# A change to a kernel

A Trainium2 kernel in raw Bass. Each change is traced through the code before it is run; then its result is given, and at the end why.

## The inputs

From the reference program:

~~~python
kernel_name = 'mk_xattn_seq_d4_seqx_r8_46a64a'
~~~

The reference program's inputs, by name, type and shape:

~~~text
x: float32 [16, 128, 256]
ctx_2048: float32 [16, 128, 256]
mask_BxS2_ik0: int32 [16, 128]
mask_Bx1xSxS2_ff0: float32 [16, 1, 128, 128]
L0_xattn_q_w: float32 [256, 256]
L0_xattn_q_b: float32 [256]
L0_xattn_kv_w: float32 [256, 512]
L0_xattn_kv_b: float32 [512]
L0_xattn_out_w: float32 [256, 256]
L0_xattn_out_b: float32 [256]
L0_xattn_postnorm_w: float32 [256]
L0_xattn_mlp_w1: float32 [256, 1024]
L0_xattn_mlp_b1: float32 [1024]
L0_xattn_mlp_w2: float32 [1024, 256]
L0_xattn_mlp_b2: float32 [256]
L1_xattn_Wq: float32 [256, 256]
L1_xattn_bq: float32 [256]
L1_xattn_Wk: float32 [256, 64]
L1_xattn_bk: float32 [64]
L1_xattn_Wv: float32 [256, 64]
L1_xattn_bv: float32 [64]
L1_xattn_Wo: float32 [256, 256]
L1_xattn_bo: float32 [256]
L1_xattn_gamma: float32 [256]
L1_xattn_beta: float32 [256]
L2_xattn_Wq: float32 [16, 128]
L2_xattn_bq: float32 [16]
L2_xattn_Wk: float32 [16, 128]
L2_xattn_bk: float32 [16]
L2_xattn_Wv: float32 [128, 128]
L2_xattn_bv: float32 [128]
L3_xattn_w_q: float32 [256, 256]
L3_xattn_w_k: float32 [256, 256]
L3_xattn_w_v: float32 [256, 256]
L3_xattn_w_o: float32 [256, 256]
L3_xattn_alpha: float32 []
~~~

## The kernel

This version passes the check below. Parts that the changes do not touch are left out, as marked.

~~~python
from contextlib import ExitStack
import concourse.bass as bass
from concourse import mybir
F32 = mybir.dt.float32
BF16 = mybir.dt.bfloat16
I32 = mybir.dt.int32
ALU = mybir.AluOpType
ACT = mybir.ActivationFunctionType
AX_X = mybir.AxisListType.X
P = 128
B = 16
J = 2
UNITS = B // J
T = J * P
H = 256
KT = H // P
NH0, D0 = 16, 16
NH1, KV1, D1 = 32, 8, 8
G1 = NH1 // KV1
FF = 4 * H
MT = FF // P
D2 = 16
S0, S1 = 96, 72
MASK_ROW = S0
R0 = S0 + 1 + 3
R1 = S1 + 3
OUT_W = 32
MASKED = -1.0e30
LOWEST = -3.4028234e38
M0_COLS = 5
EPS = 1.0e-6
WEIGHTS, CONSTANTS = 25, 12
A_Q, A_K, A_V, A_S, A_M, A_ST, A_PV, A_OT, A_FT, A_OUT, A_TILES, A_NEXT = 0, 1, 3, 5, 21, 22, 30, 31, 42, 43, 44, 10
B_KV, B_NT, B_UP, B_DOWN, B_XT, B_Q, B_V, B_TILES = 0, 1, 2, 6, 7, 8, 9, 10
C_S, C_M, C_ST, C_PV, C_TR, C_FT, C_OUT, C_TILES, C_NEXT = 0, 16, 17, 25, 27, 41, 42, 44, 12
D_K, D_V, D_KK, D_VV, D_Q, D_S, D_PT, D_PV, D_XT, D_S3, D_PT3, D_OUT, D_TILES = 0, 1, 2, 3, 4, 5, 7, 9, 10, 11, 12, 13, 14
LOAD, FIRST, SECOND, THIRD = 0, 1, 2, 3
ROUND = [
    (THIRD, "d_load"), (FIRST, "a_residual"),
    (FIRST, "a_project", 0), (THIRD, "c_scores", 1, 1), (FIRST, "a_project", 1), (SECOND, "b_norm"), (THIRD, "c_scores", 1, 2),
    (FIRST, "a_project", 2), (THIRD, "c_scores", 1, 3), (FIRST, "a_values", 0), (THIRD, "c_split"), (FIRST, "a_values", 1),
    (SECOND, "b_up", 0), (THIRD, "c_maxima"), (FIRST, "a_stack"), (FIRST, "a_gather"),
    (SECOND, "b_up", 1), (SECOND, "b_up", 2), (SECOND, "b_up", 3),
    (THIRD, "c_weights", 0, 0), (SECOND, "b_down", 0), (THIRD, "c_weights", 0, 1), (SECOND, "b_down", 1),
    (THIRD, "c_weights", 0, 2), (SECOND, "b_down", 2), (THIRD, "c_weights", 0, 3), (SECOND, "b_down", 3), (SECOND, "b_add"),
    (THIRD, "c_attend", 0), (SECOND, "b_turn"), (THIRD, "c_turn", 0), (THIRD, "c_weights", 1, 0), (THIRD, "d_context"),
    (THIRD, "c_weights", 1, 1), (SECOND, "b_project"), (FIRST, "b_residual"), (THIRD, "c_weights", 1, 2),
    (THIRD, "c_weights", 1, 3), (FIRST, "a_scores", 0, 0), (THIRD, "c_attend", 1), (SECOND, "b_keep"), (THIRD, "c_turn", 1), (FIRST, "b_keys"),
    (FIRST, "a_scores", 0, 1), (SECOND, "b_stack"), (THIRD, "c_join"), (FIRST, "a_scores", 0, 2), (THIRD, "d_context_keys"), (THIRD, "c_out", 0), (THIRD, "c_out", 1),
    (SECOND, "c_residual"), (SECOND, "b_load"), (LOAD, "a_load"), (FIRST, "a_scores", 0, 3), (THIRD, "c_norm", 0),
    (FIRST, "a_scores", 1, 0), (THIRD, "d_context_values"), (THIRD, "c_norm", 1), (FIRST, "a_scores", 1, 1), (THIRD, "c_norm", 2), (FIRST, "a_scores", 1, 2),
    (FIRST, "a_scores", 1, 3), (THIRD, "d_query"), (THIRD, "d_scores", 0), (FIRST, "a_split"), (THIRD, "d_scores", 1), (FIRST, "a_maxima"),
    (SECOND, "c_scores", 0, 0), (THIRD, "d_turn", 0), (SECOND, "c_scores", 0, 1), (THIRD, "d_turn", 1),
    (SECOND, "c_scores", 0, 2), (THIRD, "d_attend"), (FIRST, "a_weights", 0, 0), (SECOND, "c_scores", 0, 3), (FIRST, "a_weights", 0, 1),
    (THIRD, "d_x"), (FIRST, "a_weights", 0, 2), (FIRST, "a_weights", 0, 3), (THIRD, "d_text_scores"), (SECOND, "c_scores", 1, 0),
    (FIRST, "a_attend", 0), (FIRST, "a_turn", 0), (FIRST, "a_weights", 1, 0), (FIRST, "a_weights", 1, 1), (THIRD, "d_text"),
    (FIRST, "a_weights", 1, 2), (FIRST, "a_weights", 1, 3), (THIRD, "d_output"), (FIRST, "a_attend", 1),
    (FIRST, "a_turn", 1), (FIRST, "a_join"), (FIRST, "a_out"), (FIRST, "a_norm"),
]
def build(nc, x, x_t, ctx, ctx_t, mask0, mask1, mask1_t, w, out):
    with ExitStack() as stack:
        def sb(name, shape, dt=F32):
            return stack.enter_context(nc.sbuf_tensor(name, shape, dt))
        def signal(name):
            return stack.enter_context(nc.semaphore(name))
        wq0, wk0, wv0, wo0 = (sb(n, [P, KT, H]) for n in ("wq0", "wk0", "wv0", "wo0"))
        w_up, w_down = sb("w_up", [P, KT, FF]), sb("w_down", [P, MT, H])
        wq1, wkv1, wo1 = sb("wq1", [P, KT, H]), sb("wkv1", [P, KT, P]), sb("wo1", [P, KT, H])
        wq2, wk2, wv2 = sb("wq2", [P, D2]), sb("wk2", [P, D2]), sb("wv2", [P, P])
        cols = sb("cols", [P, 20])
        bq0, bk0, norm_w = cols[:, 0:2], cols[:, 2:4], cols[:, 4:6]
        b_up, bq1_raw, bkv1 = cols[:, 6:14], cols[:, 14:16], cols[:, 16:17]
        bq2, bk2, alpha = cols[0:D2, 17:18], cols[0:D2, 18:19], cols[:, 19:20]
        bv0, bo0, b_down, bo1, gamma, beta = (sb(n, [P, H]) for n in ("bv0", "bo0", "b_down", "bo1", "gamma", "beta"))
        bv2 = sb("bv2", [P, P])
        ident, ident_bf = sb("ident", [P, P]), sb("ident_bf", [P, P], BF16)
        bq1 = sb("bq1", [P, KT])
        power = sb("power", [P, J])
        spare = sb("spare", [P, 1 + C_M])
# ... lines 80 to 130 left out
        bank = {s: [stack.enter_context(nc.psum_tensor(f"bank_{s}{n}", [P, 512], F32)) for n in range(2)] for s in "abcd"}
# ... lines 132 to 151 left out
        def before(eng, sem, value):
            if not isinstance(value, int) or value > 0:
                eng.wait_ge(sem, value)
        def wait_made(eng, s, u, n):
            eng.wait_ge(made[s], u * tiles_of[s] + n + 1)
        def wait_read(eng, s, u, n):
            eng.wait_ge(read[s][n % 2], u * (tiles_of[s] // 2) + n // 2 + 1)
        def wait_bank(pe, s, u, n):
            before(pe, read[s][n % 2], u * (tiles_of[s] // 2) + n // 2)
        def before_made(eng, s, u, n):
            before(eng, made[s], (u - 1) * tiles_of[s] + n + 1)
        def before_read(eng, s, u, n):
            before(eng, read[s][n % 2], (u - 1) * (tiles_of[s] // 2) + n // 2 + 1)
        def tile(s, n):
            return bank[s][n % 2]
        def each_round(eng, steps):
            def one(i):
                for lag, name, *args in ROUND:
                    if name in steps and not (isinstance(i, int) and not 0 <= i - lag < UNITS):
                        steps[name](i - lag, *args)
            for i in range(THIRD + 1):
                one(i)
            with eng.Fori(THIRD + 1, UNITS) as i:
                one(i)
            for i in range(UNITS, UNITS + THIRD):
                one(i)
        block = stack.enter_context(nc.Block())
        @block.sync
        def _(sp):
            pairs = [(wq0, "wq0"), (wk0, "wk0"), (wv0, "wv0"), (cols, "cols"), (bv0, "bv0"), (ident, "ident"), (wo0, "wo0"),
                     (bo0, "bo0"), (w_up, "w_up"), (w_down, "w_down"), (b_down, "b_down"), (wq1, "wq1"), (wkv1, "wkv1"),
                     (wo1, "wo1"), (bo1, "bo1"), (gamma, "gamma"), (beta, "beta"), (wq2, "wq2"), (wk2, "wk2"), (wv2, "wv2"),
                     (bv2, "bv2"), (wq3, "wq3"), (wk3, "wk3"), (wv3, "wv3"), (wo3, "wo3")]
            for dst, name in pairs:
                src = w[name]
                if len(src.shape) == 1:
                    src = src.rearrange("(o f) -> o f", o=1).broadcast_to([P, src.shape[0]])
                sp.dma_start(dst if dst.shape[0] == P and name.endswith('3') else dst[:], src).then_inc(s_weights, 16)
            sp.wait_ge(s_weights, 16 * WEIGHTS)
            sp.wait_ge(s_const, CONSTANTS)
            def a_load(u):
                before_made(sp, "b", u, B_KV)
                sp.dma_start(h_t[:, :, :, 0, :], ctx_t[u]).then_inc(s_ha, 16)
                sp.dma_start(h_t[:, :, :, 1, :], x_t[u]).then_inc(s_ha, 16)
                before(sp, s_resb, u)
                sp.dma_start(x_a[:], x[u]).then_inc(s_xa, 16)
                before(sp, s_mask_b, u)
                sp.dma_start(mask_i[:], mask0[u]).then_inc(s_mask_i, 16)
            def a_gather(u):
                before_made(sp, "a", u, A_ST + 7 + A_NEXT)
                sp.wait_ge(s_q0, 4 * u + 4)
                for p, block_at in ((0, 0), (1, 3), (2, 5)):
                    for t in range(KT):
                        r = D0 * block_at + 8 * t
                        sp.dma_start(q0s[r:r + 8], q0p[:, p, t, :]).then_inc(s_q0_gather, 16)
                sp.wait_ge(s_k0, 4 * u + 4)
                for p in range(3):
                    for t in range(KT):
                        r = D0 * p + 8 * t
                        sp.dma_start(k0s[r:r + 8], k0p[:, p, t, :]).then_inc(s_k0_gather, 16)
                sp.wait_ge(s_mask_b, u + 1)
                sp.dma_start(k0s[MASK_ROW:MASK_ROW + 1],
                             mask_b[:].rearrange("o j s p -> o (j s p)").unsqueeze(1).broadcast_to([1, NH0, 2 * T])).then_inc(s_k0_stack, 16)
                sp.wait_ge(s_q0_gather, 16 * (6 * u + 6))
# ... lines 216 to 219 left out
                sp.dma_start(k0s[5 * D0:6 * D0], k0s[0:D0]).then_inc(s_k0_stack, 16)
            def a_maxima(u):
                wait_read(sp, "a", u, A_M)
                sp.dma_start(q0s[MASK_ROW + 1:R0], m0t[:]).then_inc(s_m0_stack, 16)
            def b_load(u):
                before_made(sp, "c", u, C_PV + 1 + C_NEXT)
                sp.dma_start(m_l[:], mask1[u]).then_inc(s_masks1, 16)
                sp.dma_start(m_s[:], mask1_t[u]).then_inc(s_masks1, 16)
            def b_stack(u):
                before_made(sp, "c", u, C_ST + 7 + C_NEXT)
                sp.wait_ge(s_k1, 4 * u + 4)
# ... lines 231 to 241 left out
                for to in (3, 6):
                    sp.dma_start(q1s[D1 * to:D1 * (to + 3)], q1s[0:3 * D1]).then_inc(s_q1_stack, 16)
            def c_maxima(u):
                wait_read(sp, "c", u, C_M)
                sp.dma_start(q1s[S1:R1], m1t[:]).then_inc(s_m1_stack, 16)
            def d_load(u):
                before_made(sp, "d", u, D_VV)
                sp.dma_start(ctx_d[:], ctx[u]).then_inc(s_ctxd, 16)
                sp.dma_start(ctx_td[:], ctx_t[u]).then_inc(s_ctxd, 16)
            def d_output(u):
                wait_read(sp, "d", u, D_OUT)
                sp.dma_start(out[u], x3[:]).then_inc(s_out, 16)
# ... lines 254 to 257 left out
        def _(pe):
            def dense(dst, lhs, rhs):
                for t in range(KT):
                    mm = pe.matmul(dst, lhs(t), rhs(t), start=(t == 0), stop=(t == KT - 1))
                return mm
# ... lines 263 to 268 left out
            pe.wait_ge(s_fused_read, 2)
            def a_project(u, n):
                k = A_Q + n
                if n == 0:
# ... lines 273 to 276 left out
                        mm = dense(tile("a", k)[:, m * T:(m + 1) * T].rearrange("p (j q) -> p j q", j=J), lambda t: wq0[:, t, m * P:(m + 1) * P],
                                   lambda t: h_t[:, t, :, 1, :])
                else:
                    m = k - A_K
                    mm = dense(tile("a", k)[:, :], lambda t: wk0[:, t, m * P:(m + 1) * P], lambda t: h_t[:, t].rearrange("p j s q -> p (j s q)"))
                mm.then_inc(made["a"], 1)
            def a_values(u, j):
                wait_bank(pe, "a", u, A_V + j)
                for s in range(2):
                    mm = dense(tile("a", A_V + j)[:, s * H:(s + 1) * H], lambda t: h_t[:, t, j, s, :], lambda t: wv0[:, t, :])
                mm.then_inc(made["a"], 1)
            def b_keys(u):
                wait_bank(pe, "b", u, B_KV)
                dense(tile("b", B_KV)[:, 0:T].rearrange("p (j q) -> p j q", j=J), lambda t: wkv1[:, t, :], lambda t: h_t[:, t, :, 0, :]).then_inc(made["b"], 1)
            def a_scores(u, j, pair):
                if (j, pair) == (0, 0):
                    pe.wait_ge(s_q0_stack, 16 * (3 * u + 3))
                    pe.wait_ge(s_q0_gather, 16 * (6 * u + 6))
                    pe.wait_ge(s_k0_stack, 16 * (3 * u + 3))
                    pe.wait_ge(s_k0_gather, 16 * (6 * u + 6))
                for n in (2 * pair, 2 * pair + 1):
                    k = A_S + 8 * j + n
                    wait_bank(pe, "a", u, k)
                    for h in (2 * n, 2 * n + 1):
                        mm = pe.matmul(tile("a", k)[:, (h % 2) * 2 * P:(h % 2 + 1) * 2 * P], q0s[0:S0 + 1, h, j * P:(j + 1) * P],
                                       k0s[0:S0 + 1, h, j * 2 * P:(j + 1) * 2 * P], start=True, stop=True)
                    mm.then_inc(made["a"], 1)
            def a_maxima(u):
                pe.wait_ge(s_m0, 4 * u + 4)
                wait_bank(pe, "a", u, A_M)
                for j in range(J):
                    mm = pe.transpose(tile("a", A_M).bitcast(BF16)[0:M0_COLS * NH0, j * P:(j + 1) * P], m0p[:, j].rearrange("p c h -> p (c h)"), ident_bf[:])
                mm.then_inc(made["a"], 1)
            def a_weights(u, j, pair):
                if (j, pair) == (0, 0):
                    pe.wait_ge(s_m0_stack, 16 * (u + 1))
                s = pair // 2
                for g in (pair % 2 * 2, pair % 2 * 2 + 1):
                    k = A_ST + A_NEXT * j + 4 * s + g
                    wait_bank(pe, "a", u, k)
                    for h in range(4 * g, 4 * g + 4):
                        mm = pe.matmul(tile("a", k)[:, (h % 4) * P:(h % 4 + 1) * P], k0s[0:R0, h, (2 * j + s) * P:(2 * j + s + 1) * P],
                                       q0s[0:R0, h, j * P:(j + 1) * P], start=True, stop=True)
                    mm.then_inc(made["a"], 1)
            def a_attend(u, j):
                wait_read(pe, "a", u, A_ST + A_NEXT * j + 7)
                wait_bank(pe, "a", u, A_PV + A_NEXT * j)
                for g in range(4):
                    for s in range(2):
# ... lines 326 to 328 left out
                mm.then_inc(made["a"], 1)
            def a_turn(u, j):
                wait_read(pe, "a", u, A_PV + A_NEXT * j)
                wait_bank(pe, "a", u, A_OT + A_NEXT * j)
                for g in range(4):
                    mm = pe.transpose(tile("a", A_OT + A_NEXT * j)[:, g * P:(g + 1) * P], o0t[:, g * P:(g + 1) * P], ident[:])
                mm.then_inc(made["a"], 1)
            def a_join(u):
                wait_bank(pe, "a", u, A_FT)
                wait_read(pe, "a", u, A_OT + A_NEXT)
                for j in range(J):
                    for t in range(KT):
                        mm = pe.transpose(tile("a", A_FT)[:, t * T + j * P:t * T + (j + 1) * P], o0[:, j, t * P:(t + 1) * P], ident[:])
                mm.then_inc(made["a"], 1)
            def a_out(u):
                wait_read(pe, "a", u, A_FT)
                wait_bank(pe, "a", u, A_OUT)
                for j in range(J):
                    mm = dense(tile("a", A_OUT)[:, j * H:(j + 1) * H], lambda t: f0t[:, t, j * P:(j + 1) * P], lambda t: wo0[:, t, :])
                mm.then_inc(made["a"], 1)
            def b_norm(u):
                pe.wait_ge(s_rms, 5 * u + 5)
                wait_bank(pe, "b", u, B_NT)
                for j in range(J):
                    for t in range(KT):
                        mm = pe.transpose(tile("b", B_NT)[:, t * T + j * P:t * T + (j + 1) * P], y0n[:, j, t * P:(t + 1) * P], ident[:])
                mm.then_inc(made["b"], 1)
            def b_up(u, n):
                if n == 0:
                    wait_read(pe, "b", u, B_NT)
                wait_bank(pe, "b", u, B_UP + n)
                for m in (2 * n, 2 * n + 1):
                    mm = dense(tile("b", B_UP + n)[:, (m % 2) * T:(m % 2 + 1) * T], lambda t: w_up[:, t, m * P:(m + 1) * P], lambda t: n_t[:, t, :])
                mm.then_inc(made["b"], 1)
            def b_down_(u, n):
# ... lines 364 to 369 left out
                if n == 3:
                    mm.then_inc(made["b"], 1)
            def b_turn(u):
                wait_read(pe, "b", u, B_DOWN)
                wait_bank(pe, "b", u, B_XT)
                for j in range(J):
                    for t in range(KT):
                        mm = pe.transpose(tile("b", B_XT)[:, t * T + j * P:t * T + (j + 1) * P], x1[:, j, t * P:(t + 1) * P], ident[:])
                mm.then_inc(made["b"], 1)
            def b_project(u):
                wait_read(pe, "b", u, B_XT)
                wait_bank(pe, "b", u, B_Q)
                for m in range(KT):
                    mm = dense(tile("b", B_Q)[:, m * T:(m + 1) * T], lambda t: wq1[:, t, m * P:(m + 1) * P], lambda t: x1_t[:, t, :])
                mm.then_inc(made["b"], 1)
            def b_keep(u):
                wait_read(pe, "b", u, B_KV)
                wait_bank(pe, "b", u, B_V)
                for j in range(J):
                    mm = pe.transpose(tile("b", B_V)[:, j * P:(j + 1) * P], kv1f[:, j * P:(j + 1) * P], ident[:])
                mm.then_inc(made["b"], 1)
            def c_scores(u, j, pair):
                if (j, pair) == (0, 0):
                    pe.wait_ge(s_q1_stack, 16 * (2 * u + 2))
# ... lines 394 to 396 left out
                for kv in (2 * pair, 2 * pair + 1):
# ... lines 398 to 402 left out
                    mm.then_inc(made["c"], 1)
            def c_maxima(u):
                pe.wait_ge(s_m1, 5 * u + 5)
                wait_bank(pe, "c", u, C_M)
                for j in range(J):
                    mm = pe.transpose(tile("c", C_M).bitcast(BF16)[0:3 * NH1, j * P:(j + 1) * P], m1p[:, j].rearrange("p c h -> p (c h)"), ident_bf[:])
                mm.then_inc(made["c"], 1)
            def c_weights(u, j, pair):
                if (j, pair) == (0, 0):
                    pe.wait_ge(s_m1_stack, 16 * (u + 1))
                for kv in (2 * pair, 2 * pair + 1):
                    k = C_ST + C_NEXT * j + kv
                    wait_bank(pe, "c", u, k)
                    pe.matmul(tile("c", k)[:, :].rearrange("p (g q) -> p g q", g=G1), k1s[0:R1, kv, j * P:(j + 1) * P],
                              q1s[0:R1, kv * G1:(kv + 1) * G1, j * P:(j + 1) * P], start=True, stop=True).then_inc(made["c"], 1)
            def c_attend(u, j):
                if j == 0:
                    wait_read(pe, "b", u, B_V)
                pe.wait_ge(s_exp1, 16 * u + 8 * j + 8)
                for half in range(2):
# ... lines 423 to 428 left out
                    mm.then_inc(made["c"], 1)
            def c_turn(u, j):
                for half in range(2):
                    k = C_TR + C_NEXT * j + half
# ... lines 433 to 436 left out
                    mm.then_inc(made["c"], 1)
            def c_join(u):
                wait_bank(pe, "c", u, C_FT)
                wait_read(pe, "c", u, C_TR + C_NEXT + 1)
                for j in range(J):
                    for t in range(KT):
                        mm = pe.transpose(tile("c", C_FT)[:, t * T + j * P:t * T + (j + 1) * P], o1[:, j, t * P:(t + 1) * P], ident[:])
                mm.then_inc(made["c"], 1)
            def c_out(u, j):
                if j == 0:
                    wait_read(pe, "c", u, C_FT)
                wait_bank(pe, "c", u, C_OUT + j)
                dense(tile("c", C_OUT + j)[:, 0:H], lambda t: f1t[:, t, j * P:(j + 1) * P], lambda t: wo1[:, t, :]).then_inc(made["c"], 1)
# ... lines 450 to 458 left out
            def d_context_keys(u):
                wait_bank(pe, "d", u, D_KK)
                for m in range(KT):
                    mm = dense(tile("d", D_KK)[:, m * T:(m + 1) * T], lambda t: key3[:, t, m * P:(m + 1) * P], lambda t: ctx_td[:, t, :])
                mm.then_inc(made["d"], 1)
            def d_context_values(u):
                wait_bank(pe, "d", u, D_VV)
                for j in range(J):
                    mm = dense(tile("d", D_VV)[:, j * H:(j + 1) * H], lambda t: ctx_td[:, t, j * P:(j + 1) * P], lambda t: val3[:, t, :])
                mm.then_inc(made["d"], 1)
            def d_query(u):
                pe.wait_ge(s_x2, u + 1)
                wait_bank(pe, "d", u, D_Q)
                pe.matmul(tile("d", D_Q)[0:D2, :], wq2[:], x2[:].rearrange("p j n -> p (j n)"), start=True, stop=True).then_inc(made["d"], 1)
            def d_scores(u, j):
                wait_read(pe, "d", u, D_Q)
                wait_bank(pe, "d", u, D_S + j)
                for t in range(KT):
                    mm = pe.matmul(tile("d", D_S + j)[:, t * H:(t + 1) * H], q2[:, j, t * P:(t + 1) * P], k2[:, j, :], start=True, stop=True)
                mm.then_inc(made["d"], 1)
            def d_turn(u, j):
                pe.wait_ge(s_p2n, 2 * u + j + 1)
                wait_bank(pe, "d", u, D_PT + j)
                for m in range(KT):
                    for t in range(KT):
                        mm = pe.transpose(tile("d", D_PT + j)[:, m * H + t * P:m * H + (t + 1) * P], p2[:, j, t, m * P:(m + 1) * P], ident[:])
                mm.then_inc(made["d"], 1)
            def d_attend(u):
                wait_bank(pe, "d", u, D_PV)
                for j in range(J):
                    wait_read(pe, "d", u, D_PT + j)
                    for m in range(KT):
                        mm = pe.matmul(tile("d", D_PV)[:, j * H:(j + 1) * H], v2[:, j, m, :], p2t[:, j, m, :], start=(m == 0), stop=(m == KT - 1))
                mm.then_inc(made["d"], 1)
            def d_x(u):
                wait_read(pe, "d", u, D_PV)
                wait_bank(pe, "d", u, D_XT)
                for j in range(J):
                    for t in range(KT):
                        mm = pe.transpose(tile("d", D_XT)[:, t * T + j * P:t * T + (j + 1) * P], x3[:, j, t * P:(t + 1) * P], ident[:])
                mm.then_inc(made["d"], 1)
            def d_text_scores(u):
                wait_read(pe, "d", u, D_XT)
                wait_bank(pe, "d", u, D_S3)
                for j in range(J):
                    mm = dense(tile("d", D_S3)[:, j * P:(j + 1) * P], lambda t: x3_t[:, t, j * P:(j + 1) * P], lambda t: kk3[:, t, j * P:(j + 1) * P])
                mm.then_inc(made["d"], 1)
            def d_text(u):
                wait_read(pe, "d", u, D_S3)
                wait_bank(pe, "d", u, D_PT3)
                for j in range(J):
                    mm = pe.transpose(tile("d", D_PT3)[:, j * P:(j + 1) * P], p3[:, j, :], ident[:])
                mm.then_inc(made["d"], 1)
            def d_output(u):
                wait_read(pe, "d", u, D_PT3)
                wait_bank(pe, "d", u, D_OUT)
                for j in range(J):
                    mm = pe.matmul(tile("d", D_OUT)[:, j * H:(j + 1) * H], p3t[:, j, :], vv3[:, j, :], start=True, stop=True)
                mm.then_inc(made["d"], 1)
# ... lines 518 to 525 left out
        def _(act):
# ... lines 527 to 543 left out
            def b_keys(u):
                before(act, s_k1, 4 * u)
                before_made(act, "b", u, B_V)
                wait_made(act, "b", u, B_KV)
                act.activation(kv1f[:], tile("b", B_KV)[:, 0:T], ACT.Identity, bias=bkv1).then_inc(read["b"][B_KV % 2], 1)
            def a_weights(u, j, pair):
# ... lines 550 to 552 left out
                for g in (pair % 2 * 2, pair % 2 * 2 + 1):
                    k = A_ST + A_NEXT * j + 4 * s + g
                    wait_made(act, "a", u, k)
                    act.activation(p0[:, s, 4 * g:4 * g + 4, :].rearrange("p h q -> p (h q)"), tile("a", k)[:, :], ACT.Exp,
                                   scale=1.0 / D0).then_inc(read["a"][k % 2], 1)
            def a_attend(u, j):
                wait_made(act, "a", u, A_PV + A_NEXT * j)
                act.activation(o0t[:], tile("a", A_PV + A_NEXT * j)[:, :], ACT.Copy).then_inc(read["a"][(A_PV + A_NEXT * j) % 2], 1)
            def a_join(u):
                wait_made(act, "a", u, A_FT)
                act.activation(f0t.rearrange("p t q -> p (t q)"), tile("a", A_FT)[:, :], ACT.Copy).then_inc(read["a"][A_FT % 2], 1)
            def a_out(u):
                before(act, s_rms, 5 * u)
                before_made(act, "b", u, B_NT)
                wait_read(act, "a", u, A_OUT)
                for j in range(J):
                    act.activation(y0n[:, j, :], y0[:, j, :], ACT.Square, accum_out=ss0[:, j:j + 1]).then_inc(s_rms, 1)
            def b_norm(u):
                before_made(act, "b", u, B_UP + 3)
                wait_made(act, "b", u, B_NT)
                for t in range(KT):
                    ins = act.activation(n_t[:, t, :], tile("b", B_NT)[:, t * T:(t + 1) * T], ACT.Copy, scale=norm_w[:, t:t + 1])
                ins.then_inc(read["b"][B_NT % 2], 1)
            def b_up_(u, n):
                if n == 0:
                    wait_made(act, "a", u, A_PV + A_NEXT)
                wait_made(act, "b", u, B_UP + n)
                for m in (2 * n, 2 * n + 1):
                    ins = act.activation(up[:, m, :], tile("b", B_UP + n)[:, (m % 2) * T:(m % 2 + 1) * T], ACT.Gelu_apprx_tanh, bias=b_up[:, m:m + 1])
                ins.then_inc(read["b"][(B_UP + n) % 2], 1)
            def b_turn(u):
                wait_made(act, "b", u, B_XT)
                act.activation(x1_t[:].rearrange("p t q -> p (t q)"), tile("b", B_XT)[:, :], ACT.Copy).then_inc(read["b"][B_XT % 2], 1)
            def b_keep(u):
                before_made(act, "c", u, C_PV + 1 + C_NEXT)
                wait_made(act, "b", u, B_Q)
                for m in range(KT):
                    ins = act.activation(q1f[:, m, :], tile("b", B_Q)[:, m * T:(m + 1) * T], ACT.Identity, bias=bq1[:, m:m + 1], scale=float(D1) ** -0.5)
                ins.then_inc(read["b"][B_Q % 2], 1)
            def c_weights(u, j, pair):
                for kv in (2 * pair, 2 * pair + 1):
                    wait_read(act, "c", u, C_ST + C_NEXT * j + kv)
                    rows = p1[:, kv * G1:(kv + 1) * G1, :]
                    act.activation(rows, rows, ACT.Exp).then_inc(s_exp1, 1)
            def c_attend(u, j):
                for half in range(2):
                    k = C_PV + C_NEXT * j + half
                    wait_made(act, "c", u, k)
                    act.activation(o1t[:, half, :], tile("c", k)[:, :], ACT.Copy).then_inc(read["c"][k % 2], 1)
            def c_join(u):
                wait_made(act, "c", u, C_FT)
                act.activation(f1t[:].rearrange("p t q -> p (t q)"), tile("c", C_FT)[:, :], ACT.Copy).then_inc(read["c"][C_FT % 2], 1)
            def d_context(u):
                wait_made(act, "d", u, D_K)
                act.activation(k2[:].rearrange("p j n -> p (j n)"), tile("d", D_K)[0:D2, :], ACT.Identity, bias=bk2).then_inc(read["d"][D_K % 2], 1)
            def d_context_keys(u):
                wait_made(act, "d", u, D_KK)
                act.activation(kk3[:].rearrange("p t s -> p (t s)"), tile("d", D_KK)[:, :], ACT.Copy).then_inc(read["d"][D_KK % 2], 1)
            def d_context_values(u):
                wait_made(act, "d", u, D_VV)
                act.activation(vv3[:].rearrange("p j o -> p (j o)"), tile("d", D_VV)[:, :], ACT.Copy).then_inc(read["d"][D_VV % 2], 1)
            def d_query(u):
                wait_made(act, "d", u, D_Q)
                act.activation(q2[:].rearrange("p j n -> p (j n)"), tile("d", D_Q)[0:D2, :], ACT.Identity, bias=bq2).then_inc(read["d"][D_Q % 2], 1)
            def d_scores(u, j):
                before(act, s_p2n, 2 * (u - 1) + j + 1)
                act.wait_ge(s_m2, 2 * u + j + 1)
                for t in range(KT):
                    ins = act.activation(p2[:, j, t, :], tile("d", D_S + j)[:, t * H:(t + 1) * H], ACT.Exp, bias=m2[:, j, t:t + 1],
                                         accum_out=sum2[:, j, t:t + 1])
                ins.then_inc(read["d"][(D_S + j) % 2], 1)
            def d_turn(u, j):
                wait_made(act, "d", u, D_PT + j)
                act.activation(p2t[:, j].rearrange("p m n -> p (m n)"), tile("d", D_PT + j)[:, :], ACT.Copy).then_inc(read["d"][(D_PT + j) % 2], 1)
            def d_x(u):
                wait_made(act, "d", u, D_XT)
                act.activation(x3_t.rearrange("p t q -> p (t q)"), tile("d", D_XT)[:, :], ACT.Copy).then_inc(read["d"][D_XT % 2], 1)
            def d_text_scores(u):
                act.wait_ge(s_m3, 2 * u + 2)
                for j in range(J):
                    ins = act.activation(p3[:, j, :], tile("d", D_S3)[:, j * P:(j + 1) * P], ACT.Exp, bias=m3s[:, j:j + 1], scale=1.0 / 16,
                                         accum_out=sum3[:, j:j + 1])
                ins.then_inc(read["d"][D_S3 % 2], 1)
# ... lines 636 to 641 left out
        def _(dve):
# ... lines 643 to 653 left out
            def high(u, full, pieces, sem, gathered, dmas):
                before(dve, gathered, 16 * dmas * u)
                dve.tensor_copy(pieces, full).then_inc(sem, 1)
            def middle(u, rest, pieces, sem):
                dve.wait_ge(sem, 4 * u + 2)
                dve.tensor_copy(pieces, rest).then_inc(sem, 1)
            def split_maxima(steps, m, rest, pieces, sem):
                dve.tensor_copy(pieces[:, :, 0, :], m).then_inc(sem, 1)
                dve.wait_ge(sem, steps + 1)
                dve.tensor_tensor(rest, m, pieces[:, :, 0, :], ALU.subtract).then_inc(sem, 1)
                dve.wait_ge(sem, steps + 2)
                dve.tensor_copy(pieces[:, :, 1, :], rest).then_inc(sem, 1)
                dve.wait_ge(sem, steps + 3)
                dve.tensor_tensor(pieces[:, :, 2, :], rest, pieces[:, :, 1, :], ALU.subtract).then_inc(sem, 1)
            def a_project(u, n):
                if n == 0:
                    before(dve, s_k0_stack, 16 * 3 * u)
                    dve.wait_ge(s_mask_i, 16 * (u + 1))
                    dve.tensor_scalar(mask_b[:, :, 0, :], mask_i[:], 0.0, MASKED, ALU.is_equal, ALU.mult).then_inc(s_mask_b, 1)
                    wait_read(dve, "a", u, A_Q)
                    high(u, q0f, q0p[:, 0], s_q0, s_q0_gather, 6)
                elif n == KT:
                    for m in range(KT):
                        wait_read(dve, "a", u, A_K + m)
                    high(u, k0f, k0p[:, 0], s_k0, s_k0_gather, 6)
            def a_values(u, j):
                wait_made(dve, "a", u, A_V + j)
                dve.tensor_tensor(v0[:, j, :, :, 0:D0], tile("a", A_V + j)[:, :].rearrange("p (s h d) -> p s h d", s=2, h=NH0),
                                  bv0[:].rearrange("p (o h d) -> p o h d", o=1, h=NH0).broadcast_to([P, 2, NH0, D0]),
                                  ALU.add).then_inc(read["a"][(A_V + j) % 2], 1)
            def a_stack(u):
                middle(u, q0f, q0p[:, 1], s_q0)
                middle(u, k0f, k0p[:, 1], s_k0)
            def a_scores(u, j, pair):
                if (j, pair) == (0, 0):
                    before(dve, s_m0, 4 * u)
                for n in (2 * pair, 2 * pair + 1):
                    k = A_S + 8 * j + n
                    wait_made(dve, "a", u, k)
                    dve.tensor_reduce(m0[:, j, 2 * n:2 * n + 2], tile("a", k)[:, :].rearrange("p (h n) -> p h n", h=2), AX_X, ALU.max,
                                      negate=True).then_inc(read["a"][k % 2], 1)
            def a_split(u):
                for n in (14, 15):
                    wait_read(dve, "a", u, A_S + n)
                split_maxima(4 * u, m0[:], m0r[:], m0p, s_m0)
            def a_maxima(u):
                before(dve, s_m0_stack, 16 * u)
                wait_made(dve, "a", u, A_M)
                dve.tensor_copy(m0t[:], tile("a", A_M).bitcast(BF16)[0:3 * NH0, 0:T]).then_inc(read["a"][A_M % 2], 1)
            def a_turn(u, j):
                heads = tile("a", A_OT + A_NEXT * j)[:, :].rearrange("p (h e) -> p h e", h=NH0)
                wait_made(dve, "a", u, A_OT + A_NEXT * j)
                dve.reciprocal(rc0[:, j, :].unsqueeze(2), heads[:, :, D0:D0 + 1]).then_inc(s_rc0, 1)
                dve.wait_ge(s_rc0, 2 * u + j + 1)
                dve.tensor_tensor(o0[:, j, :].rearrange("p (h d) -> p h d", h=NH0), heads[:, :, 0:D0],
                                  rc0[:, j, :].unsqueeze(2).broadcast_to([P, NH0, D0]), ALU.mult).then_inc(read["a"][(A_OT + A_NEXT * j) % 2], 1)
            def a_out(u):
                dve.wait_ge(s_res0, u + 1)
                wait_made(dve, "a", u, A_OUT)
                dve.tensor_tensor(y0[:], tile("a", A_OUT)[:, :].rearrange("p (j h) -> p j h", j=J), res0[:], ALU.add).then_inc(read["a"][A_OUT % 2], 1)
            def a_norm(u):
                dve.wait_ge(s_rms, 5 * u + 2)
                dve.tensor_scalar(ms0[:], ss0[:], 1.0 / H, EPS, ALU.mult, ALU.add).then_inc(s_rms, 1)
                dve.wait_ge(s_rms, 5 * u + 4)
                for j in range(J):
                    ins = dve.tensor_scalar(y0n[:, j, :], y0[:, j, :], rs0[:, j:j + 1], None, ALU.mult)
                ins.then_inc(s_rms, 1)
            def b_add(u):
                dve.wait_ge(s_resb, u + 1)
                before(dve, s_res1, u)
                wait_made(dve, "b", u, B_DOWN)
                dve.tensor_tensor(x1[:], tile("b", B_DOWN)[:, :].rearrange("p (j h) -> p j h", j=J), res_b[:], ALU.add).then_inc(read["b"][B_DOWN % 2], 1)
            def b_keep(u):
                wait_read(dve, "b", u, B_Q)
                high(u, q1f, q1p[:, 0], s_q1, s_q1_gather, 6)
# ... lines 729 to 732 left out
                dve.tensor_copy(v1[:, :, :, 0:D1], tile("b", B_V)[:, 0:T].rearrange("p (j c) -> p j c", j=J)[:, :, KV1 * D1:]
                                .rearrange("p j (k d) -> p j k d", d=D1)).then_inc(read["b"][B_V % 2], 1)
            def b_stack(u):
                middle(u, k1r, k1p[:, 1], s_k1)
                middle(u, q1f, q1p[:, 1], s_q1)
            def c_scores(u, j, pair):
                if (j, pair) == (0, 0):
                    dve.wait_ge(s_masks1, 16 * (2 * u + 2))
                    before(dve, s_m1, 5 * u)
                for n in (2 * pair, 2 * pair + 1):
# ... lines 743 to 748 left out
                    ins.then_inc(read["c"][k % 2], 1)
            def c_split(u):
                for n in (14, 15):
                    wait_read(dve, "c", u, C_S + n)
                dve.tensor_scalar(m1[:], m1[:], -1.0, None, ALU.mult).then_inc(s_m1, 1)
                dve.wait_ge(s_m1, 5 * u + 1)
                split_maxima(5 * u + 1, m1[:], m1r[:], m1p, s_m1)
            def c_maxima(u):
                before(dve, s_m1_stack, 16 * u)
                wait_made(dve, "c", u, C_M)
                dve.tensor_copy(m1t[:], tile("c", C_M).bitcast(BF16)[0:3 * NH1, 0:T]).then_inc(read["c"][C_M % 2], 1)
            def c_weights(u, j, pair):
                if (j, pair) == (0, 0):
                    before_made(dve, "d", u, D_OUT)
                    dve.wait_ge(s_q1, 4 * u + 4)
                    dve.wait_ge(s_k1, 4 * u + 4)
                for kv in (2 * pair, 2 * pair + 1):
                    k = C_ST + C_NEXT * j + kv
                    wait_made(dve, "c", u, k)
                    dve.tensor_tensor(p1[:, kv * G1:(kv + 1) * G1, :], tile("c", k)[:, :].rearrange("p (g s) -> p g s", g=G1),
                                      m_s[:, j:j + 1, :].broadcast_to([P, G1, P]), ALU.add).then_inc(read["c"][k % 2], 1)
            def c_turn(u, j):
                for half in range(2):
                    k = C_TR + C_NEXT * j + half
# ... lines 773 to 776 left out
                    dve.tensor_tensor(o1[:, j, half * P:(half + 1) * P].rearrange("p (k g d) -> p g k d", k=4, g=G1), heads[:, :, :, 0:D1],
                                      rc1[:, half].unsqueeze(3).broadcast_to([P, G1, 4, D1]), ALU.mult).then_inc(read["c"][k % 2], 1)
            def c_out(u, j):
                if j == 0:
                    dve.wait_ge(s_res1, u + 1)
                    before(dve, s_x2, u)
                wait_made(dve, "c", u, C_OUT + j)
                dve.tensor_tensor(y1[:, j, :], tile("c", C_OUT + j)[:, 0:H], res1[:, j, :], ALU.add).then_inc(read["c"][(C_OUT + j) % 2], 1)
            def c_norm(u, part):
                if part == 0:
                    for j in range(J):
                        wait_read(dve, "c", u, C_OUT + j)
                        dve.bn_stats(st1[:, j, :], y1[:, j, :]).then_inc(s_ln, 1)
                elif part == 1:
                    dve.wait_ge(s_ln, 8 * u + 2)
                    dve.memset(spare[:, 0:1], 0.0)
                    for j in range(J):
                        dve.bn_aggr(mv1[:, j, :], st1[:, j, :]).then_inc(s_ln, 1)
                    dve.wait_ge(s_ln, 8 * u + 4)
                    dve.tensor_scalar(ve1[:], mv1[:, :, 1], EPS, None, ALU.add).then_inc(s_ln, 1)
                else:
                    dve.wait_ge(s_ln, 8 * u + 6)
                    for j in range(J):
                        dve.tensor_scalar(y1[:, j, :], y1[:, j, :], mv1[:, j, 0:1], rs1[:, j:j + 1], ALU.subtract, ALU.mult).then_inc(s_ln, 1)
            def d_context(u):
                wait_made(dve, "d", u, D_V)
                dve.tensor_tensor(v2[:].rearrange("p j t c -> p (j t) c"), tile("d", D_V)[:, :].rearrange("p (j c) -> p j c", j=J * KT),
                                  bv2[:].unsqueeze(1).broadcast_to([P, J * KT, P]), ALU.add).then_inc(read["d"][D_V % 2], 1)
            def d_scores(u, j):
                wait_made(dve, "d", u, D_S + j)
                dve.tensor_reduce(m2[:, j, :], tile("d", D_S + j)[:, :].rearrange("p (t m) -> p t m", t=KT), AX_X, ALU.max,
                                  negate=True).then_inc(s_m2, 1)
            def d_turn(u, j):
                wait_read(dve, "d", u, D_S + j)
                dve.reciprocal(rc2[:, j, :], sum2[:, j, :]).then_inc(s_rc2, 1)
                dve.wait_ge(s_rc2, 2 * u + j + 1)
                for t in range(KT):
                    ins = dve.tensor_scalar(p2[:, j, t, :], p2[:, j, t, :], rc2[:, j, t:t + 1], None, ALU.mult)
                ins.then_inc(s_p2n, 1)
            def d_attend(u):
                before(dve, s_out, 16 * u)
                wait_made(dve, "d", u, D_PV)
                dve.tensor_tensor(x3[:], tile("d", D_PV)[:, :].rearrange("p (j n) -> p j n", j=J), x2[:], ALU.add).then_inc(read["d"][D_PV % 2], 1)
            def d_text_scores(u):
                wait_made(dve, "d", u, D_S3)
                dve.tensor_reduce(m3[:], tile("d", D_S3)[:, 0:T].rearrange("p (j s) -> p j s", j=J), AX_X, ALU.max, negate=True).then_inc(s_m3, 1)
                dve.wait_ge(s_m3, 2 * u + 1)
                dve.tensor_scalar(m3s[:], m3[:], 1.0 / 16, None, ALU.mult).then_inc(s_m3, 1)
            def d_text(u):
                wait_read(dve, "d", u, D_S3)
                dve.reciprocal(rc3[:], sum3[:]).then_inc(s_r3, 1)
                dve.wait_ge(s_r3, 2 * u + 1)
                dve.tensor_scalar(ar3[:], rc3[:], alpha, None, ALU.mult).then_inc(s_r3, 1)
                wait_made(dve, "d", u, D_PT3)
                dve.tensor_copy(p3t.rearrange("p j q -> p (j q)"), tile("d", D_PT3)[:, 0:T]).then_inc(read["d"][D_PT3 % 2], 1)
            def d_output(u):
                dve.wait_ge(s_r3, 2 * u + 2)
                wait_made(dve, "d", u, D_OUT)
                for j in range(J):
                    ins = dve.scalar_tensor_tensor(out=x3[:, j, :], in0=tile("d", D_OUT)[:, j * H:(j + 1) * H], scalar=ar3[:, j:j + 1],
                                                   in1=x3[:, j, :], op0=ALU.mult, op1=ALU.add)
                ins.then_inc(read["d"][D_OUT % 2], 1)
            each_round(dve, dict(a_project=a_project, a_values=a_values, a_stack=a_stack, a_scores=a_scores, a_split=a_split,
                                 a_maxima=a_maxima, a_turn=a_turn, a_out=a_out, a_norm=a_norm, b_add=b_add, b_keep=b_keep,
                                 b_stack=b_stack, c_scores=c_scores, c_split=c_split, c_maxima=c_maxima, c_weights=c_weights,
                                 c_turn=c_turn, c_out=c_out, c_norm=c_norm, d_context=d_context, d_scores=d_scores, d_turn=d_turn,
                                 d_attend=d_attend, d_text_scores=d_text_scores, d_text=d_text, d_output=d_output))
        @block.gpsimd
        def _(pool):
            pool.memset(power[:], -0.5).then_inc(s_const, 1)
            pool.wait_ge(s_weights, 16 * WEIGHTS)
            pool.wait_ge(s_const, CONSTANTS)
            def a_residual(u):
                pool.wait_ge(s_xa, 16 * (u + 1))
                before_read(pool, "a", u, A_OUT)
                pool.tensor_tensor(res0[:], x_a[:], bo0[:].unsqueeze(1).broadcast_to([P, J, H]), ALU.add).then_inc(s_res0, 1)
            def b_residual(u):
                before_read(pool, "b", u, B_DOWN)
                pool.tensor_tensor(res_b[:], x_a[:], b_down[:].unsqueeze(1).broadcast_to([P, J, H]), ALU.add).then_inc(s_resb, 1)
            def rest(u, to, full, piece, sem):
                pool.wait_ge(sem, 4 * u + 1)
                pool.tensor_tensor(to, full, piece, ALU.subtract).then_inc(sem, 1)
            def low(u, piece, left, middle, sem):
                pool.wait_ge(sem, 4 * u + 3)
                pool.tensor_tensor(piece, left, middle, ALU.subtract).then_inc(sem, 1)
            def a_project(u, n):
                if n == 0:
                    rest(u, q0f, q0f, q0p[:, 0], s_q0)
                elif n == KT:
                    rest(u, k0f, k0f, k0p[:, 0], s_k0)
            def a_stack(u):
                low(u, q0p[:, 2], q0f, q0p[:, 1], s_q0)
                low(u, k0p[:, 2], k0f, k0p[:, 1], s_k0)
            def a_norm(u):
                pool.wait_ge(s_rms, 5 * u + 3)
                pool.tensor_tensor(rs0[:], ms0[:], power[:], ALU.pow).then_inc(s_rms, 1)
            def b_stack(u):
                before_made(pool, "c", u, C_PV + 1 + C_NEXT)
                rest(u, k1r, kv1f[0:KV1 * D1], k1p[:, 0], s_k1)
                rest(u, q1f, q1f, q1p[:, 0], s_q1)
                low(u, k1p[:, 2], k1r, k1p[:, 1], s_k1)
                low(u, q1p[:, 2], q1f, q1p[:, 1], s_q1)
            def c_residual(u):
                wait_read(pool, "b", u, B_DOWN)
                for j in range(J):
                    before_read(pool, "c", u, C_OUT + j)
                pool.tensor_tensor(res1[:], x1[:], bo1[:].unsqueeze(1).broadcast_to([P, J, H]), ALU.add).then_inc(s_res1, 1)
            def c_norm(u, part):
                if part != 2:
                    return
                pool.wait_ge(s_ln, 8 * u + 5)
                pool.tensor_tensor(rs1[:], ve1[:], power[:], ALU.pow).then_inc(s_ln, 1)
                pool.wait_ge(s_ln, 8 * u + 8)
                before(pool, s_x2, u)
                pool.tensor_tensor(y1[:], y1[:], gamma[:].unsqueeze(1).broadcast_to([P, J, H]), ALU.mult).then_inc(s_g, 1)
                pool.wait_ge(s_g, u + 1)
                before_made(pool, "d", u, D_Q)
                before_read(pool, "d", u, D_PV)
                pool.tensor_tensor(x2[:], y1[:], beta[:].unsqueeze(1).broadcast_to([P, J, H]), ALU.add).then_inc(s_x2, 1)
            each_round(pool, dict(a_residual=a_residual, b_residual=b_residual, a_project=a_project, a_stack=a_stack, a_norm=a_norm, b_stack=b_stack,
                                  c_residual=c_residual, c_norm=c_norm))
def kernel(**inputs):
# ... lines 899 to 902 left out
    def by_partition(m):
        return m.reshape(-1, P, m.shape[1]).transpose(1, 0, 2)
    def channel_major(heads, channels):
        return np.arange(heads * channels).reshape(heads, channels).T.ravel()
    def column(v):
        return v.reshape(-1, P).T
# ... lines 909 to 927 left out
    def tokens(m):
        return m.reshape(UNITS, J, P, m.shape[2]).transpose(0, 2, 1, 3)
    def features(m):
        return m.reshape(UNITS, J, P, KT, P).transpose(0, 4, 3, 1, 2)
# ... lines 932 to 936 left out
    aps = {name: nc.dram_tensor("in_" + name, v.shape, mybir.dt.from_np(v.dtype), kind="ExternalInput").ap() for name, v in arrays.items()}
    out = nc.dram_tensor("out", (UNITS, P, J, H), F32, kind="ExternalOutput").ap()
# ... lines 939 to 942 left out
~~~

## The check

Each version is built for the chip and then run in the instruction-level simulator with its race detector on. The run must end, and the outputs must be finite and agree with the reference within bounds. A version can fail by a data race, a semaphore race, a deadlock, NaN or inf, wrong values, a read of memory that it has not written, or a refusal by the build. The simulator fills memory that was never written with NaN and refuses most reads of bytes that still belong to an earlier tile.

## Change 1, to the kernel above

~~~diff
--- before.py
+++ after.py
@@ -30,32 +30,32 @@
 M0_COLS = 5
 EPS = 1.0e-6
 WEIGHTS, CONSTANTS = 25, 12
-A_Q, A_K, A_V, A_S, A_M, A_ST, A_PV, A_OT, A_FT, A_OUT, A_TILES, A_NEXT = 0, 1, 3, 5, 21, 22, 30, 31, 42, 43, 44, 10
+A_Q, A_K, A_S, A_V, A_M, A_ST, A_PV, A_OT, A_FT, A_OUT, A_TILES, A_NEXT = 0, 1, 3, 11, 21, 22, 30, 31, 42, 43, 44, 10
 B_KV, B_NT, B_UP, B_DOWN, B_XT, B_Q, B_V, B_TILES = 0, 1, 2, 6, 7, 8, 9, 10
 C_S, C_M, C_ST, C_PV, C_TR, C_FT, C_OUT, C_TILES, C_NEXT = 0, 16, 17, 25, 27, 41, 42, 44, 12
 D_K, D_V, D_KK, D_VV, D_Q, D_S, D_PT, D_PV, D_XT, D_S3, D_PT3, D_OUT, D_TILES = 0, 1, 2, 3, 4, 5, 7, 9, 10, 11, 12, 13, 14
 LOAD, FIRST, SECOND, THIRD = 0, 1, 2, 3
 ROUND = [
-    (THIRD, "d_load"), (FIRST, "a_residual"),
-    (FIRST, "a_project", 0), (THIRD, "c_scores", 1, 1), (FIRST, "a_project", 1), (SECOND, "b_norm"), (THIRD, "c_scores", 1, 2),
-    (FIRST, "a_project", 2), (THIRD, "c_scores", 1, 3), (FIRST, "a_values", 0), (THIRD, "c_split"), (FIRST, "a_values", 1),
-    (SECOND, "b_up", 0), (THIRD, "c_maxima"), (FIRST, "a_stack"), (FIRST, "a_gather"),
-    (SECOND, "b_up", 1), (SECOND, "b_up", 2), (SECOND, "b_up", 3),
+    (FIRST, "a_residual"), (FIRST, "a_project", 0), (THIRD, "c_scores", 1, 1), (FIRST, "a_project", 1), (SECOND, "b_norm"),
+    (THIRD, "c_scores", 1, 2), (FIRST, "a_project", 2), (THIRD, "c_scores", 1, 3), (SECOND, "b_up", 0), (THIRD, "c_split"),
+    (SECOND, "b_up", 1), (THIRD, "c_maxima"), (FIRST, "a_stack"), (FIRST, "a_gather"), (SECOND, "b_up", 2), (SECOND, "b_up", 3),
     (THIRD, "c_weights", 0, 0), (SECOND, "b_down", 0), (THIRD, "c_weights", 0, 1), (SECOND, "b_down", 1),
     (THIRD, "c_weights", 0, 2), (SECOND, "b_down", 2), (THIRD, "c_weights", 0, 3), (SECOND, "b_down", 3), (SECOND, "b_add"),
-    (THIRD, "c_attend", 0), (SECOND, "b_turn"), (THIRD, "c_turn", 0), (THIRD, "c_weights", 1, 0), (THIRD, "d_context"),
-    (THIRD, "c_weights", 1, 1), (SECOND, "b_project"), (FIRST, "b_residual"), (THIRD, "c_weights", 1, 2),
-    (THIRD, "c_weights", 1, 3), (FIRST, "a_scores", 0, 0), (THIRD, "c_attend", 1), (SECOND, "b_keep"), (THIRD, "c_turn", 1), (FIRST, "b_keys"),
-    (FIRST, "a_scores", 0, 1), (SECOND, "b_stack"), (THIRD, "c_join"), (FIRST, "a_scores", 0, 2), (THIRD, "d_context_keys"), (THIRD, "c_out", 0), (THIRD, "c_out", 1),
-    (SECOND, "c_residual"), (SECOND, "b_load"), (LOAD, "a_load"), (FIRST, "a_scores", 0, 3), (THIRD, "c_norm", 0),
-    (FIRST, "a_scores", 1, 0), (THIRD, "d_context_values"), (THIRD, "c_norm", 1), (FIRST, "a_scores", 1, 1), (THIRD, "c_norm", 2), (FIRST, "a_scores", 1, 2),
-    (FIRST, "a_scores", 1, 3), (THIRD, "d_query"), (THIRD, "d_scores", 0), (FIRST, "a_split"), (THIRD, "d_scores", 1), (FIRST, "a_maxima"),
-    (SECOND, "c_scores", 0, 0), (THIRD, "d_turn", 0), (SECOND, "c_scores", 0, 1), (THIRD, "d_turn", 1),
-    (SECOND, "c_scores", 0, 2), (THIRD, "d_attend"), (FIRST, "a_weights", 0, 0), (SECOND, "c_scores", 0, 3), (FIRST, "a_weights", 0, 1),
-    (THIRD, "d_x"), (FIRST, "a_weights", 0, 2), (FIRST, "a_weights", 0, 3), (THIRD, "d_text_scores"), (SECOND, "c_scores", 1, 0),
-    (FIRST, "a_attend", 0), (FIRST, "a_turn", 0), (FIRST, "a_weights", 1, 0), (FIRST, "a_weights", 1, 1), (THIRD, "d_text"),
-    (FIRST, "a_weights", 1, 2), (FIRST, "a_weights", 1, 3), (THIRD, "d_output"), (FIRST, "a_attend", 1),
-    (FIRST, "a_turn", 1), (FIRST, "a_join"), (FIRST, "a_out"), (FIRST, "a_norm"),
+    (THIRD, "c_attend", 0), (SECOND, "b_turn"), (THIRD, "c_turn", 0), (THIRD, "c_weights", 1, 0), (FIRST, "b_residual"),
+    (THIRD, "c_weights", 1, 1), (SECOND, "b_project"), (THIRD, "c_weights", 1, 2), (FIRST, "a_scores", 0, 0),
+    (THIRD, "c_weights", 1, 3), (FIRST, "a_scores", 0, 1), (THIRD, "c_attend", 1), (SECOND, "b_keep"), (THIRD, "c_turn", 1),
+    (FIRST, "b_keys"), (FIRST, "a_scores", 0, 2), (SECOND, "b_stack"), (THIRD, "c_join"), (FIRST, "a_scores", 0, 3),
+    (FIRST, "a_values", 0), (THIRD, "c_out", 0), (THIRD, "c_out", 1), (SECOND, "c_residual"), (FIRST, "a_scores", 1, 0),
+    (THIRD, "c_norm", 0), (FIRST, "a_values", 1), (SECOND, "b_load"), (FIRST, "a_scores", 1, 1), (THIRD, "c_norm", 1),
+    (THIRD, "d_context_values"), (FIRST, "a_scores", 1, 2), (THIRD, "c_norm", 2), (FIRST, "a_scores", 1, 3), (FIRST, "a_split"),
+    (THIRD, "d_query"), (FIRST, "a_maxima"), (LOAD, "a_load"), (SECOND, "d_load"), (THIRD, "d_scores", 0), (THIRD, "d_scores", 1),
+    (THIRD, "d_scale", 0), (SECOND, "c_scores", 0, 0), (THIRD, "d_turn", 0), (THIRD, "d_scale", 1), (FIRST, "a_weights", 0, 0),
+    (SECOND, "c_scores", 0, 1), (THIRD, "d_turn", 1), (FIRST, "a_weights", 0, 1), (SECOND, "c_scores", 0, 2), (THIRD, "d_attend"),
+    (FIRST, "a_weights", 0, 2), (FIRST, "a_weights", 0, 3), (SECOND, "c_scores", 0, 3), (THIRD, "d_x"), (FIRST, "a_attend", 0),
+    (THIRD, "d_text_scores"), (FIRST, "a_turn", 0), (SECOND, "c_scores", 1, 0), (FIRST, "a_weights", 1, 0),
+    (FIRST, "a_weights", 1, 1), (THIRD, "d_text"), (FIRST, "a_weights", 1, 2), (FIRST, "a_weights", 1, 3), (THIRD, "d_output"),
+    (FIRST, "a_attend", 1), (SECOND, "d_context"), (FIRST, "a_turn", 1), (SECOND, "d_context_keys"), (FIRST, "a_join"),
+    (FIRST, "a_out"), (FIRST, "a_norm"),
 ]
 def build(nc, x, x_t, ctx, ctx_t, mask0, mask1, mask1_t, w, out):
     with ExitStack() as stack:
@@ -191,6 +191,7 @@
             sp.wait_ge(s_const, CONSTANTS)
             def a_load(u):
                 before_made(sp, "b", u, B_KV)
+                before_made(sp, "a", u, A_V + 1)
                 sp.dma_start(h_t[:, :, :, 0, :], ctx_t[u]).then_inc(s_ha, 16)
                 sp.dma_start(h_t[:, :, :, 1, :], x_t[u]).then_inc(s_ha, 16)
                 before(sp, s_resb, u)
@@ -295,7 +296,7 @@
                     pe.wait_ge(s_k0_stack, 16 * (3 * u + 3))
                     pe.wait_ge(s_k0_gather, 16 * (6 * u + 6))
                 for n in (2 * pair, 2 * pair + 1):
-                    k = A_S + 8 * j + n
+                    k = A_S + A_NEXT * j + n
                     wait_bank(pe, "a", u, k)
                     for h in (2 * n, 2 * n + 1):
                         mm = pe.matmul(tile("a", k)[:, (h % 2) * 2 * P:(h % 2 + 1) * 2 * P], q0s[0:S0 + 1, h, j * P:(j + 1) * P],
@@ -688,13 +689,13 @@
                 if (j, pair) == (0, 0):
                     before(dve, s_m0, 4 * u)
                 for n in (2 * pair, 2 * pair + 1):
-                    k = A_S + 8 * j + n
+                    k = A_S + A_NEXT * j + n
                     wait_made(dve, "a", u, k)
                     dve.tensor_reduce(m0[:, j, 2 * n:2 * n + 2], tile("a", k)[:, :].rearrange("p (h n) -> p h n", h=2), AX_X, ALU.max,
                                       negate=True).then_inc(read["a"][k % 2], 1)
             def a_split(u):
-                for n in (14, 15):
-                    wait_read(dve, "a", u, A_S + n)
+                for n in (6, 7):
+                    wait_read(dve, "a", u, A_S + A_NEXT + n)
                 split_maxima(4 * u, m0[:], m0r[:], m0p, s_m0)
             def a_maxima(u):
                 before(dve, s_m0_stack, 16 * u)
@@ -806,7 +807,7 @@
                 wait_made(dve, "d", u, D_S + j)
                 dve.tensor_reduce(m2[:, j, :], tile("d", D_S + j)[:, :].rearrange("p (t m) -> p t m", t=KT), AX_X, ALU.max,
                                   negate=True).then_inc(s_m2, 1)
-            def d_turn(u, j):
+            def d_scale(u, j):
                 wait_read(dve, "d", u, D_S + j)
                 dve.reciprocal(rc2[:, j, :], sum2[:, j, :]).then_inc(s_rc2, 1)
                 dve.wait_ge(s_rc2, 2 * u + j + 1)
@@ -839,7 +840,7 @@
             each_round(dve, dict(a_project=a_project, a_values=a_values, a_stack=a_stack, a_scores=a_scores, a_split=a_split,
                                  a_maxima=a_maxima, a_turn=a_turn, a_out=a_out, a_norm=a_norm, b_add=b_add, b_keep=b_keep,
                                  b_stack=b_stack, c_scores=c_scores, c_split=c_split, c_maxima=c_maxima, c_weights=c_weights,
-                                 c_turn=c_turn, c_out=c_out, c_norm=c_norm, d_context=d_context, d_scores=d_scores, d_turn=d_turn,
+                                 c_turn=c_turn, c_out=c_out, c_norm=c_norm, d_context=d_context, d_scores=d_scores, d_scale=d_scale,
                                  d_attend=d_attend, d_text_scores=d_text_scores, d_text=d_text, d_output=d_output))
         @block.gpsimd
         def _(pool):
~~~

### Trace

1. Hunks in order.
- Constants: `A_S` goes 5 to 3 and `A_V` goes 3 to 11. This renumbers tiles of stream "a", which fixes their bank (`n % 2`) and their values on `made["a"]` and `read["a"]`.
- `ROUND`: `a_values` moves in among the `a_scores`; `d_load`, `d_context` and `d_context_keys` become SECOND; `d_scale` is new; `a_load` moves later.
- `a_load`: one more wait on `made["a"]` for tile `A_V + 1`, ahead of the `h_t` loads.
- PE `a_scores`: `k = A_S + A_NEXT * j + n`.
- DVE `a_scores` has the same formula, and `a_split` waits for tiles `A_S + A_NEXT + 6` and `+ 7`.
- DVE `d_turn` becomes `d_scale` (`rc2`, `p2`, `s_rc2`, `s_p2n`), and the step dictionary follows.

2. Tile numbers. `a_project` gives 0, 1, 2. `a_scores` with j=0 gives 3 to 10. `a_values` gives 11 and 12. `a_scores` with j=1 gives 3+10+n, so 13 to 20. `A_M` is 21, and `A_ST` is 22 with j=1 at 32 to 39. `A_PV` is 30 and 40, `A_OT` is 31 and 41, `A_FT` is 42 and `A_OUT` is 43. All 44 numbers are used once, so the numbering has neither hole nor overlap. In a scheme of counts, a count is sure to stand for its tile only if the issue order on PE also equals the number order.

3. What the waits assume. `wait_made` waits for `u * tiles_of[s] + n + 1`, which means tile n must be the (n+1)th increment. `wait_bank` waits for `u * (tiles_of[s] // 2) + n // 2` on `read[s][n % 2]`, which means every lower tile of that bank has been read. With 44 tiles that is 22 reads per bank per unit.

4. New issue order of stream "a", taken from `ROUND`. It has `a_project` 0, 1, 2, then `a_scores` (0,0), (0,1), (0,2), (0,3), then `a_values` 0. After it come `c_out` 0 and 1, `c_residual`, `a_scores` (1,0), `c_norm` 0, `a_values` 1, `b_load` and `a_scores` (1,1). In tile numbers this is 0 to 11, then 13, 14, then 12, then 15, 16. Tile 12 is issued after 13 and 14. Does some count absorb the swap?

5. The first trip is round i=1, u=0; only FIRST steps and `a_load` are active there. PE up to tile 11:
- Tiles 3 to 10 are each reduced by DVE with `.then_inc(read["a"][k % 2], 1)`. Tile 3 needs `read["a"][1]` >= 1 and tile 4 needs `read["a"][0]` >= 2. Tiles 0 and 2 are even and tile 1 is odd, so both counts can be met by the project reads. The ACT side of `a_project` is left out, but the DVE waits for A_Q and A_K show one read per tile.
- Tile 11 (`a_values` 0) waits for `read["a"][1]` >= 5, from tiles 1, 3, 5, 7, 9. It is met, and `made["a"]` becomes 12. DVE waits for 12, writes `v0` for j=0 and makes the odd reads 6.

6. PE `a_scores(0, 1, 0)`. n=0 gives k=13: `wait_bank` needs `read["a"][1]` >= 13 // 2 = 6, from tiles 1, 3, 5, 7, 9, 11. It passes, and `made["a"]` becomes 13. n=1 gives k=14: `wait_bank` needs `read["a"][0]` >= 7. Even tiles issued so far are 0, 2, 4, 6, 8, 10, six in number. The seventh read can only be that of tile 12, whose matmul stands in `a_values(0, 1)`, behind this very wait in PE's program. PE stops.

7. Can DVE supply that seventh read in another way? DVE runs the same `ROUND`, so after `a_values` 0 it enters `a_scores(0, 1, 0)`. For k=13 it executes `wait_made(dve, "a", u, k)`, that is `made["a"]` >= 14. The value is 13, since tile 14 has not been issued. DVE stops before reaching `a_values` 1. Even if it read tile 13, that increment would go to `read["a"][1]`, not to bank 0.

8. Can ACT add to `read["a"][0]`? Its printed readers on this stream are `a_weights`, `a_attend` and `a_join`, on tiles 22 and above, all needing larger `made["a"]` values. Its left-out `a_project` belongs to tiles 0 to 2, already counted. Extra reads there would contradict the 22 per bank that the waits use in every unit. Pool's printed steps increment none of these semaphores. The cycle is PE at `read["a"][0]` >= 7 and DVE at `made["a"]` >= 14, closed on every schedule.

9. Is some failure possible before it? With u=0, `a_load(0)` has a negative threshold, so `before` skips it. In round 1 SP passes `a_gather(0)` and then meets `a_maxima(0)`, which waits for the read of tile 21. That wait stands before `a_load(1)`, so no second load touches `h_t` while tiles are pending. The gathers depend on `s_q0` and `s_k0`, fed by `a_project` and `a_stack`, all ahead of `a_scores` (0,0) in `ROUND`. No operand changed shape or memory, so nothing new meets a build rule.

10. Remaining places. The new wait in `a_load` is (u-1)*44 + 13 on `made["a"]`. With the swap, the 13th increment is that of tile 13, while `a_values` 1 would be the 15th, so that guard would be early; execution never gets there. `a_split` waits for tiles 19 and 20, the last two scores, which is consistent.

11. Stream "d". `d_context(u)` and `d_context_keys(u)` run at the end of round u+2, `d_context_values(u)` in round u+3 before `d_query(u)`. The order 0, 1, 2 then 3 onward survives, and unit u-1's `d_output` (tile 13) is issued before them. `d_load(u)` comes after `d_context_values(u-1)`, and its wait is (u-1)*14 + 4, which that step supplies. `d_scale` 0 precedes `d_turn` 0 and `d_scale` 1 precedes `d_turn` 1, and `s_p2n` counts match. The body of `d_context` is left out on PE and is not judged.

12. Weighing. The stop in steps 6 and 7 comes in the first active unit, depends on no timing, and precedes the early guard of step 10. The forecast is a deadlock between PE and DVE in round 1.

Verdict before the run: it deadlocks (chance of passing: 2 in 100).

### Result

The version deadlocked.

~~~text
DeadlockException: Deadlock detected!
simulate(): machine quiescent with 62 timeline(s) still parked — deadlock:
  core 0 I-107: parked on SemWait { wait: SyncWait { sync_type: semaphore, id: 105, ant_name: Some("a_read1"), wait_mode: sem_ge_imm, wait_value: Some(11), wait_reg: None }, receive_overhead_ns: 0 }
  core 0 I-3535: parked on SemWait { wait: SyncWait { sync_type: semaphore, id: 100, ant_name: Some("a_made"), wait_mode: sem_ge_imm, wait_value: Some(23), wait_reg: None }, receive_overhead_ns: 8 }
  core 0 I-4449: parked on SemWait { wait: SyncWait { sync_type: semaphore, id: 100, ant_name: Some("a_made"), wait_mode: sem_ge_imm, wait_value: Some(14), wait_reg: None }, receive_overhead_ns: 7 }
[cut]
~~~

## Trying a fix

Steps 6 and 7 already found the fault: DVE's wait is the printed `a_made` >= 14. The others are SP's `a_maxima`, `a_read1` >= 11, and ACT's `a_weights`, `a_made` >= 23. PE's line is cut. Issuing `a_values` 1 before `a_scores` (1,0) restores tile order.

~~~diff
--- before.py
+++ after.py
@@ -46,6 +46,6 @@
     (THIRD, "c_weights", 1, 3), (FIRST, "a_scores", 0, 1), (THIRD, "c_attend", 1), (SECOND, "b_keep"), (THIRD, "c_turn", 1),
     (FIRST, "b_keys"), (FIRST, "a_scores", 0, 2), (SECOND, "b_stack"), (THIRD, "c_join"), (FIRST, "a_scores", 0, 3),
-    (FIRST, "a_values", 0), (THIRD, "c_out", 0), (THIRD, "c_out", 1), (SECOND, "c_residual"), (FIRST, "a_scores", 1, 0),
-    (THIRD, "c_norm", 0), (FIRST, "a_values", 1), (SECOND, "b_load"), (FIRST, "a_scores", 1, 1), (THIRD, "c_norm", 1),
+    (FIRST, "a_values", 0), (THIRD, "c_out", 0), (THIRD, "c_out", 1), (SECOND, "c_residual"), (FIRST, "a_values", 1),
+    (THIRD, "c_norm", 0), (FIRST, "a_scores", 1, 0), (SECOND, "b_load"), (FIRST, "a_scores", 1, 1), (THIRD, "c_norm", 1),
     (THIRD, "d_context_values"), (FIRST, "a_scores", 1, 2), (THIRD, "c_norm", 2), (FIRST, "a_scores", 1, 3), (FIRST, "a_split"),
     (THIRD, "d_query"), (FIRST, "a_maxima"), (LOAD, "a_load"), (SECOND, "d_load"), (THIRD, "d_scores", 0), (THIRD, "d_scores", 1),
~~~

Stream "a" is then issued as 0 to 43 in order. Tile 12 needs six even reads, from 0 to 10, and its own read is the seventh that tile 14 wants. The new `a_load` guard, the 13th increment, now means `a_values` 1. No count or space changes. The remaining risk is a second fault behind the first, likely in left-out waits or shared buffers that the moved stream "d" steps touch; the printed waits there hold. Chance of passing: 84 in 100.

The patched version passed the check.

The pass confirms the trace's cycle as the fault, and that no second one shows in the simulator; the patched version was not run on a chip. The `a_load` guard was not tested alone. The patch cures the fault. It gives up the first score pair of j=1 between the two `a_values`. By the same arithmetic renumbering should also do (not run): `a_scores` (1,0) as 12 and 13, `a_values` 1 as 14, with their formulas and the guard mended.

## Why change 1 failed

The deciding rule is the code's own arithmetic in `wait_bank` and `wait_made`: tile n stands for a count of increments, so a count is sure to stand for its tile only while the stream is issued in number order. Before the change `ROUND` kept it: both `a_values`, numbered 3 and 4, came before every `a_scores`, numbered 5 to 20.

A chip would hang too (not run): the Trainium skill's page on debugging hangs names an unsatisfiable set of semaphore waits as a usual cause.

The trace in hindsight. The forecast was right, for the true cause. Steps 4, 6 and 7 decided it, and they hold when recounted. The message shows DVE's wait, and its line on `a_read1` fits SP's stop before `a_load(1)` from step 9, though it names no engine. Step 8 rested partly on ACT's left-out `a_project`, argued from 22 reads per bank. Step 10's guard is early by count, but that would not have been a second fault: SP's `a_maxima(u-1)` stands before `a_load(u)` and waits for the read of tile 21, which PE issues after both `a_values`. In the patched version `a_values` 1 is the 13th increment. Step 11 left the PE body of `d_context` unjudged; the patched version passed with the moved stream "d" steps in place.

To carry over. When a change renumbers or moves tiles whose waits are counts of increments, write out the tile numbers in `ROUND` order and check that they rise by one. Where they do not, compute the bank threshold, and the reader's threshold on `made`, at the first tile out of order and at those that follow it.
